# A change to a kernel

A Trainium2 kernel in raw Bass. Each change is traced through the code before it is run; then its result is given, and at the end why.

## The inputs

The reference program's inputs, by name, type and shape:

~~~text
L0_attn_x: float32 [2, 2048, 256]
L0_attn_Wqkv: float32 [768, 256]
L0_attn_Wproj: float32 [256, 256]
L0_attn_bproj: float32 [256]
L0_ffn_gate_w: float32 [8, 256]
L0_ffn_w1: float32 [8, 256, 256]
L0_ffn_w3: float32 [8, 256, 256]
L0_ffn_w2: float32 [8, 256, 256]
L1_attn_Wq: float32 [256, 256]
L1_attn_Wk: float32 [256, 256]
L1_attn_Wv: float32 [256, 256]
L1_attn_Wo: float32 [256, 256]
L1_ffn_centroid: float32 [8, 256]
L1_ffn_Wg: float32 [8, 256, 684]
L1_ffn_bg: float32 [8, 684]
L1_ffn_W1: float32 [8, 256, 684]
L1_ffn_b1: float32 [8, 684]
L1_ffn_W2: float32 [8, 684, 256]
L1_ffn_b2: float32 [8, 256]
~~~

## The kernel

This version passes the check below. Parts that the changes do not touch are left out, as marked.

~~~python
from contextlib import ExitStack
import concourse.bass as bass
from concourse import mybir
ALU = mybir.AluOpType
ACT = mybir.ActivationFunctionType
AX = mybir.AxisListType
F32 = mybir.dt.float32
BF16 = mybir.dt.bfloat16
F16 = mybir.dt.float16
I32 = mybir.dt.int32
U32 = mybir.dt.uint32
P = 128
T, C = 4096, 256
KC = C // P
NT = T // P
NB = 2
TB = NT // NB
TS = T // NB
H, D = 16, 16
E = 8
# ... lines 21 to 24 left out
NTILE = 2 * T // P + E - 1
# ... lines 26 to 28 left out
GR = 4
HR = 64
# ... lines 31 to 37 left out
NBC = 2
ds = bass.ds
class Serial:
    def __init__(self, eng, sem):
        self.eng, self.sem, self.n = eng, sem, 0
    def __call__(self, ins):
        ins.then_inc(self.sem, 1)
        self.n += 1
        self.eng.wait_ge(self.sem, self.n)
class Stage:
# ... lines 48 to 59 left out
    def sb(self, name, shape, dt=F32, side="left"):
        return self.stack.enter_context(self.nc.sbuf_tensor(f"{self.name}_{name}", shape, dt, side=side))
    def ps(self, name, shape, dt=F32):
        return self.stack.enter_context(self.nc.psum_tensor(f"{self.name}_{name}", shape, dt))
    def sem(self, name):
        self.held.append(self.nc.alloc_semaphore(f"{self.name}_{name}"))
        return self.held[-1]
    def sems(self, name, n):
        return [self.sem(f"{name}{i}") for i in range(n)]
class Step:
# ... lines 70 to 79 left out
    def again(self, eng, sem, value):
        if not isinstance(value, int) or value > 0:
            eng.wait_ge(sem, value)
# ... lines 83 to 95 left out
def constants(nc, st, k):
# ... lines 97 to 105 left out
    with Stage(nc, "cst") as s:
# ... lines 107 to 109 left out
        filled, picked, turned = s.sem("filled"), s.sem("picked"), s.sem("turned")
# ... lines 111 to 132 left out
            def _(dve):
                dve.wait_ge(filled, 6)
                dve.tensor_copy(k.lane[:, :], tmp[:, :]).then_inc(turned, 1)
                dve.tensor_copy(k.odd_rows[:, :], todd[:, :]).then_inc(turned, 1)
                dve.tensor_copy(k.lane1[:, :], tcol[:, :]).then_inc(turned, 1)
                dve.tensor_copy(k.onesb[:, :], k.ones[:, :]).then_inc(turned, 1)
                dve.wait_ge(picked, 3)
                dve.tensor_copy(k.identh[:, :], k.ident[:, :]).then_inc(turned, 1)
def transpose_squares(nc, k, name, squares, small, stream):
    N = len(squares)
    with Stage(nc, name) as s:
# ... lines 144 to 148 left out
        loaded = s.sems("loaded", N)
        sm_loaded = s.sem("sm_loaded")
        turned, sm_turned = s.sem("turned"), s.sem("smt")
        def out_of(n):
            return ps[:, n, :].rearrange("p (k c) -> p k c", k=KC)
        with nc.Block() as block:
            @block.sync
            def _(sp):
                for n, (src, _) in enumerate(squares):
                    sp.dma_start(raw[:, n, :, :], src.rearrange("(b p) c -> p b c", p=P)).then_inc(loaded[n], 16)
                for j, (src, _) in enumerate(small):
                    sp.dma_start(rawsm[:, j, :], src).then_inc(sm_loaded, 16)
                load_stream(sp)
            @block.tensor
            def _(pe):
                for n in range(N):
                    pe.wait_ge(loaded[n], 16)
                    for kk in range(KC):
                        for b in range(KC):
                            mm = pe.transpose(ps[:, n, kk * C + b * P:kk * C + (b + 1) * P],
                                              raw[:, n, b, kk * P:(kk + 1) * P], k.ident[:, :])
                    mm.then_inc(turned, 1)
                pe.wait_ge(sm_loaded, 16 * len(small))
                for j in range(len(small)):
                    for kk in range(KC):
                        mm = pe.transpose(pss[:, (j * KC + kk) * E:(j * KC + kk + 1) * E],
                                          rawsm[:, j, kk * P:(kk + 1) * P], k.ident[0:E, 0:E])
                mm.then_inc(sm_turned, 1)
            @block.vector
            def _(dve):
                stream_sums(dve)
            @block.scalar
            def _(act):
                for n, (_, dst) in enumerate(squares):
                    act.wait_ge(turned, n + 1)
                    act.activation(dst, out_of(n), ACT.Copy)
                act.wait_ge(sm_turned, 1)
                for j, (_, dst) in enumerate(small):
                    act.activation(dst, pss[:, j * KC * E:(j + 1) * KC * E].rearrange("p (k e) -> p k e", k=KC),
                                   ACT.Copy)
def tile(ap, t):
    return ap[:, ds(t, 1), :].rearrange("p a c -> p (a c)")
class Norm:
    def __init__(self, s, k):
        self.k, self.std = k, s.sb("std", [P, NT])
        self.merged, self.rooted, self.inverted = s.sem("merged"), s.sem("rooted_var"), s.sem("inverted_std")
# ... lines 195 to 209 left out
def stream_loads(nc, k, s, x, bproj):
    G = 4
    in_, b_in = s.sems("xin", NT // G), s.sem("bin")
    def sync(sp):
        xd = x.rearrange("b (p t) c -> p b t c", p=P)
        for g in range(NT // G):
            bb, t0 = g * G // TB, g * G % TB
            sp.dma_start(k.x[:, g * G:(g + 1) * G, :], xd[:, bb, t0:t0 + G, :]).then_inc(in_[g], 16)
# ... lines 218 to 225 left out
def linear_attention_in(nc, k):
    CH = BANK
    TC = CH // P
    NCH = T // CH
    SCH = NCH // NB
    with Stage(nc, "lai") as s:
# ... lines 232 to 236 left out
        kx = s.sb("kx", [P, NB, KC, C + 1])
        kxT = s.sb("kxT", [P, KC, NB * KC, P])
# ... lines 239 to 243 left out
        (start, normed, x_turned, x_out, projected, clipped, raised, phi_ready, kx_added, kx_saved, kx_turned,
         kx_out, kv_ready) = (
            s.sem(v) for v in ("start", "normed", "xturned", "xout", "projected", "clipped", "raised", "phi", "kxadded",
# ... lines 247 to 249 left out
        with nc.Block() as block:
            @block.sync
            def _(sp):
                for src, slot in k.expert_squares:
                    sp.dma_start(slot, src.rearrange("(b p) c -> p b c", p=P)).then_inc(k.experts_in, 16)
            @block.gpsimd
            def _(pool):
                pool.memset(xn[:, :, :, C:C + 1], 1.0).then_inc(start, 1)
            @block.vector
            def _(dve):
# ... lines 260 to 302 left out
                dve.tensor_tensor(k.kvd[:, :, :, 0:P].rearrange("p b k c -> p (b k) c"),
                                  psQ[:, 0, :].rearrange("p (n c) -> p n c", c=P),
                                  k.blockdiag[:, :].unsqueeze(1).to_broadcast([P, NB * KC, P]), ALU.mult)
            @block.scalar
            def _(act):
                norm.scalar(act)
                for c in range(NCH + 1):
                    if c < NCH:
                        for kk in range(KC):
                            act.wait_ge(x_turned, c * 2 + kk + 1)
                            if c >= 2:
                                act.wait_ge(projected, (c - 1) * 4)
                            act.activation(xnT[:, c % 2, kk, :], psT[:, kk, :], ACT.Copy).then_inc(x_out, 1)
                    if c:
                        for u in range(4):
                            act.wait_ge(clipped, (c - 1) * 4 + u + 1)
                            act.activation(low[:, u, :], low[:, u, :], ACT.Exp).then_inc(raised, 1)
                for cc in range(KC):
                    act.wait_ge(kx_turned, 1)
                    act.activation(kxT[:, cc, :, :].rearrange("p n c -> p (n c)"), psT[:, cc, :],
                                   ACT.Copy).then_inc(kx_out, 1)
            @block.tensor
            def _(pe):
                pe.wait_ge(start, 1)
                def turn(c):
                    pe.wait_ge(normed, (c + 1) * TC)
                    for kk in range(KC):
# ... lines 330 to 334 left out
                        mm.then_inc(x_turned, 1)
# ... lines 336 to 370 left out
                for cc in range(KC):
                    for n in range(NB * KC):
# ... lines 373 to 376 left out
                for n in range(NB * KC):
# ... lines 378 to 383 left out
def linear_attention_out(nc, k):
    NPR = NT // 2
    HH = H // KC
    with Stage(nc, "lao") as s:
# ... lines 388 to 394 left out
        (biased, multiplied, guarded, inverted, divided, o_turned, o_out, y_ready, y_added) = (
            s.sem(v) for v in ("biased", "mult", "guarded", "inverted", "div", "oturned", "oout", "y", "yadd"))
        def sums(j):
            v = psN[:, j, :, 0:KC * (P + HH)].rearrange("p t (k c) -> p t k c", k=KC)
            return v[:, :, :, 0:P].rearrange("p t k (h d) -> p t k h d", d=D), v[:, :, :, P:P + HH]
        with nc.Block() as block:
            @block.gpsimd
            def _(pool):
                for n in range(NPR):
                    x = k.x[:, 2 * n:2 * n + 2, :]
                    pool.tensor_tensor(x, x, k.bproj[:, :].unsqueeze(1).to_broadcast([P, 2, C]),
                                       ALU.add).then_inc(biased, 1)
            @block.tensor
            def _(pe):
                for st in range(NPR + 2):
                    if st < NPR:
# ... lines 411 to 413 left out
                        for q in range(2):
                            t = 2 * n + q
                            for kk in range(KC):
                                mm = pe.matmul(psN[:, n % 2, q, kk * (P + HH):(kk + 1) * (P + HH)],
                                               k.qT[:, kk, t * P:(t + 1) * P], k.kvd[:, t // TB, kk, :],
# ... lines 419 to 441 left out
            def _(act):
                for n in range(NPR):
                    act.wait_ge(o_turned, n + 1)
                    if n >= 2:
                        act.wait_ge(y_ready, n - 1)
                    act.activation(oT[:, n % 2, :, :, :].rearrange("p k q c -> p (k q c)"), psT[:, n % 2, :],
                                   ACT.Copy).then_inc(o_out, 1)
            @block.vector
            def _(dve):
                for st in range(NPR + 3):
                    if st < NPR:
                        n = st
                        num, d = sums(n % 2)
# ... lines 455 to 472 left out
                                          k.x[:, 2 * n:2 * n + 2, :], ALU.add).then_inc(y_added, 1)
                    if st >= 3:
                        n = st - 3
                        dve.wait_ge(y_added, n + 1)
                        for t in range(2 * n, 2 * n + 2):
                            dve.bn_stats(k.st6[:, t, :], k.x[:, t, :])
def route(nc, k, name, layer, gateT, x, meanwhile=None):
    with Stage(nc, name) as s:
        G, R, GW = 4, 8, 32
        area = s.sb("area", [P, (R + 10) * C])
        xn = area[:, 0:R * C].rearrange("p (r c) -> p r c", c=C)
        xnT = area[:, R * C:(R + 8) * C].rearrange("p (r k c) -> p r k c", r=2, k=KC)
        LT = s.sb("LT", [P, P])
        gate = s.sb("gate", [P, KC, GW])
# ... lines 487 to 495 left out
        normed, turned, x_out, scored, scores_out, logits, csq_ready = (
            s.sem(v) for v in ("normed", "turned", "xout", "scored", "scoresout", "logits", "csq"))
        stored = s.sems("stored", R // G)
# ... lines 499 to 503 left out
        m1, m2, c1, row, row2 = (s.sb(v, [P, NT]) for v in ("m1", "m2", "c1", "row", "row2"))
        p12 = s.sb("p12", [P, NT, 2])
        w12 = s.sb("w12", [P, NT, 2])
        hi, lo, dstv = (s.sb(v, [P, NT, 2]) for v in ("hi", "lo", "dstv"))
# ... lines 508 to 522 left out
        raw, pad, big = (area[:, at + n * NTILE:at + (n + 1) * NTILE] for n in range(3))
        assert at + 3 * NTILE <= (R + 10) * C
        chain, soft, softed, sums_asked, sums_ready, matched, hot, weighted, tab_added = (
            s.sem(v) for v in ("chain", "soft", "softed", "asked", "sums", "matched", "hot", "weighted", "tabadd"))
        squares = k.expert_squares if layer == 0 else []
        gate_clear, gate_in = s.sem("gateclear"), s.sem("gatein")
        w_turned, w_out = s.sem("wturned"), s.sem("wout")
# ... lines 530 to 534 left out
        with nc.Block() as block:
            @block.sync
            def _(sp):
                for g in range(NT // G):
                    j = g % (R // G)
                    sp.wait_ge(normed, (g + 1) * G)
                    sp.dma_start(xn_d[:, g * G:(g + 1) * G, :], xn[:, j * G:(j + 1) * G, :]).then_inc(stored[j], 16)
                if meanwhile:
                    meanwhile(sp)
                for j in range(R // G):
                    sp.wait_ge(stored[j], 16 * (NT // R))
            @block.scalar
            def _(act):
# ... lines 548 to 563 left out
                if layer == 0:
# ... lines 565 to 585 left out
            def _(pool):
                pool.memset(gate[:, :, :], 0.0).then_inc(gate_clear, 1)
            @block.tensor
            def _(pe):
# ... lines 590 to 618 left out
                if layer == 1:
# ... lines 620 to 648 left out
            def _(dve):
# ... lines 650 to 660 left out
                ser(dve.tensor_scalar(desc[:, :], k.lane[:, 0:E], -1.0, float(E), ALU.mult, ALU.add))
                if layer == 1:
# ... lines 663 to 667 left out
                if layer == 0:
# ... lines 669 to 675 left out
                else:
                    ser(dve.tensor_tensor(xsq[:, :], k.rstd[:, :], k.rstd[:, :], ALU.mult))
                    ser(dve.scalar_tensor_tensor(xsq[:, :], xsq[:, :], float(C), k.mv[:, :, 1], ALU.mult, ALU.mult))
# ... lines 679 to 696 left out
                if layer == 0:
# ... lines 698 to 715 left out
                ser(dve.tensor_scalar(nf[:, :], incl[:, NT - 1, :], float(P - 1), None, ALU.add))
# ... lines 717 to 721 left out
                ser(dve.tensor_scalar(first[:, :], first[:, :], float(P), None, ALU.mult))
# ... lines 723 to 726 left out
                for j, one in enumerate((one1, one2)):
                    ser(dve.tensor_tensor(work[:, :, :], one[:, :, :], pos[:, :, :], ALU.mult))
                    ser(dve.tensor_reduce(dstv[:, :, j], work[:, :, :], AX.X, ALU.add))
                flat = dstv[:, :, :].rearrange("p t j -> p (t j)")
                ser(dve.tensor_copy(pi[:, :], flat))
                ser(dve.tensor_scalar(pj[:, :], pi[:, :], 7, None, ALU.logical_shift_right))
                ser(dve.tensor_copy(hi[:, :, :].rearrange("p t j -> p (t j)"), pj[:, :]))
                ser(dve.tensor_scalar(pj[:, :], pi[:, :], P - 1, None, ALU.bitwise_and))
                ser(dve.tensor_copy(lo[:, :, :].rearrange("p t j -> p (t j)"), pj[:, :]))
                ser(dve.tensor_scalar(row[:, :], k.lane[:, 0:NT], k.lane_row[:, 0:1], 1.0, ALU.add, ALU.add))
                ser(dve.tensor_copy(dstv[:, :, 0], row[:, :]))
                ser(dve.tensor_scalar(dstv[:, :, 1], row[:, :], float(T), None, ALU.add))
                for j in range(R // G):
                    dve.wait_ge(stored[j], 16 * (NT // R))
                def wide(ap, n, width):
                    v = ap[:, n * PG // 2:(n + 1) * PG // 2, :].rearrange("p t j -> p (t j)")
                    return v.unsqueeze(2).to_broadcast([P, PG, width])
                def lanes(width):
                    return k.lane[:, 0:width].unsqueeze(1).to_broadcast([P, PG, width])
                for n in range(NPG):
# ... lines 747 to 749 left out
                    dve.tensor_tensor(hiEq[:, r, :, :], lanes(NTILE), wide(hi, n, NTILE),
                                      ALU.is_equal).then_inc(matched, 1)
                    dve.tensor_tensor(oneLo[:, r, :, :], lanes(P), wide(lo, n, P), ALU.is_equal)
                    dve.wait_ge(matched, n + 1)
                    dve.tensor_tensor(oneHi[:, r, :, 0, :], hiEq[:, r, :, :], wide(dstv, n, NTILE),
# ... lines 755 to 758 left out
                ser(dve.tensor_scalar(tes[:, :], tes[:, :], float(E - 1), None, ALU.min))
                ser(dve.tensor_copy(k.tile_expert[:, :], tes[0:1, :]))
                dve.wait_ge(tab_added, NPG)
                ser(dve.tensor_copy(k.wgt[:, :], psTab[:, NTILE:2 * NTILE]))
                ser(dve.tensor_copy(raw[:, :], psTab[:, 0:NTILE]))
                ser(dve.tensor_scalar(pad[:, :], raw[:, :], 0.0, None, ALU.is_equal))
                ser(dve.tensor_scalar(big[:, :], k.odd_rows[:, 0:NTILE], k.lane1[:, 0:1], None, ALU.add))
                ser(dve.tensor_tensor(big[:, :], big[:, :], pad[:, :], ALU.mult))
                ser(dve.tensor_scalar(pad[:, :], pad[:, :], float(2 * T + 1), -1.0, ALU.mult, ALU.add))
                ser(dve.tensor_tensor(raw[:, :], raw[:, :], pad[:, :], ALU.add))
                ser(dve.tensor_tensor(raw[:, :], raw[:, :], big[:, :], ALU.add))
                ser(dve.tensor_copy(k.dst[:, :], raw[:, :]))
                ser(dve.tensor_scalar(k.tok[:, :], k.dst[:, :], T - 1, None, ALU.bitwise_and))
def slot_transfers(pool, k, xg, y, got, put, x_turned, y_done):
    LAG = GR + 2
    for at in range(NTILE + LAG):
        if at < NTILE:
            t, g = at, at % GR
            if t >= GR:
                pool.wait_ge(got[g], t // GR * 16)
                pool.wait_ge(x_turned, t - GR + 1)
            pool.indirect_dma_start(xg[:, g, :], None, k.xn_d,
                                    bass.IndirectOffsetOnAxis(k.tok[:, t:t + 1].bitcast(U32), 0)).then_inc(got[g], 16)
        if at >= LAG:
            t, j = at - LAG, at % 2
            if t >= 2:
# ... lines 785 to 791 stand in the diff
    with Stage(nc, "ex0") as s:
        xg = s.sb("xg", [P, GR, C])
        xT = s.sb("xT", [P, 2, KC, P])
        sg = s.sb("sg", [P, 2, F0])
# ... lines 796 to 802 left out
        (x_turned, x_out, h_ready, gated, h_done, h_turned, h_out, y_ready, y_done) = (
            s.sem(v) for v in ("xturned", "xout", "hready", "gated", "hdone", "hturned", "hout", "yready",
                               "ydone"))
        got, put = s.sems("got", GR), s.sems("put", 2)
        AR = 4
        piece = s.sb("piece", [P, AR, AC])
        piece_in, piece_seen = s.sems("piecein", AR), s.sem("pieceseen")
        BP = 96
        rows = s.sb("biasrows", [BP, NBC, E * F1 // BP])
        rows_in, cleared = s.sem("rowsin"), s.sem("cleared")
        assert NAC == NTILE + 1
        with nc.Block() as block:
            @block.sync
            def _(sp):
                flat = [w.rearrange("e c f -> (e c f)").rearrange("(p n) -> p n", p=P) for w in k.wgu_src]
                for n, w in enumerate(k.w1_src):
                    sp.dma_start(k.w1_raw[:, n, :, :], w.rearrange("(b p) c -> p b c", p=P)).then_inc(k.w1_in, 16)
                sp.dma_start(k.cent_raw[:, :], k.cent_src).then_inc(k.w1_in, 16)
                for n, b in enumerate(k.b_src):
                    sp.dma_start(rows[:, n, :], b.rearrange("e f -> (e f)").rearrange("(p n) -> p n", p=BP)).then_inc(rows_in, 16)
                for n in range(NAC):
                    if n >= AR:
                        sp.wait_ge(piece_seen, n - AR + 1)
                    m = n % (NAC // 3)
                    sp.dma_start(piece[:, n % AR, :], flat[n // (NAC // 3)][:, m * AC:(m + 1) * AC]).then_inc(
                        piece_in[n % AR], 16)
            @block.gpsimd
            def _(pool):
                slot_transfers(pool, k, xg, y, got, put, x_turned, y_done)
            @block.tensor
            def _(pe):
                for st in steps(pe, NTILE, 8, 3):
                    eh, ey = (pe.value_load(k.tile_expert[0:1, ds(st.tile(lag), 1)], min_val=0, max_val=E - 1)
                              if st.on(lag) else None for lag in (1, 3))
                    if st.on(0):
                        t, g, j = st.tile(0), st.slot(0, GR), st.slot(0, 2)
                        pe.wait_ge(got[g], st.lap(0, GR) * 16 + 16)
                        st.again(pe, x_out, t - 1)
                        for kk in range(KC):
                            mm = pe.transpose(psX[:, j, kk * P:(kk + 1) * P], xg[:, g, kk * P:(kk + 1) * P],
                                              k.ident[:, :])
                        mm.then_inc(x_turned, 1)
# ... lines 845 to 861 left out
                    if st.on(3):
                        t, j = st.tile(3), st.slot(3, 2)
                        pe.wait_ge(h_out, t + 1)
                        st.again(pe, y_done, t - 1)
# ... lines 866 to 871 left out
            def _(act):
                for st in steps(act, NTILE, 8, 2):
                    if st.on(0):
                        t, j = st.tile(0), st.slot(0, 2)
                        act.wait_ge(x_turned, t + 1)
# ... lines 877 to 891 left out
            def _(dve):
# ... lines 893 to 895 left out
                dve.tensor_reduce(k.amax[0:BP, NAC:NAC + NBC], rows[:, :, :], AX.X, ALU.max, apply_absolute_value=True)
                for st in steps(dve, NTILE, 4, 1):
# ... lines 898 to 906 left out
                    if st.on(1):
                        t, j = st.tile(1), st.slot(1, 2)
                        dve.wait_ge(y_ready, t + 1)
                        st.again(dve, put[j], st.lap(1, 2) * 16)
                        dve.tensor_scalar(y[:, j, :], psY[:, j, 0:C], k.wgt[:, ds(t, 1)], None,
                                          ALU.mult).then_inc(y_done, 1)
                a = (NAC - 1) % AR
                dve.wait_ge(piece_in[a], ((NAC - 1) // AR + 1) * 16)
                dve.tensor_reduce(k.amax[:, NAC - 1:NAC], piece[:, a, :], AX.X, ALU.max,
                                  apply_absolute_value=True).then_inc(piece_seen, 1)
def combine(nc, k, name, x_out_dram):
    G = 4
    R = 4
    with Stage(nc, name) as s:
        y = s.sb("y", [P, R, 2, G, C])
        got, paired, added, out_sem = s.sems("got", R), s.sem("paired"), s.sem("added"), s.sem("out")
        y0 = k.y_d[0:2 * T, :].rearrange("(n p t) c -> p n t c", p=P, n=2)
        with nc.Block() as block:
            @block.sync
            def _(sp):
                for g in range(NT // G):
                    if g >= R:
                        sp.wait_ge(added, g - R + 1)
                    for n in range(2):
                        sp.dma_start(y[:, g % R, n, :, :], y0[:, n, g * G:(g + 1) * G, :]).then_inc(got[g % R], 16)
            @block.vector
            def _(dve):
                for g in range(NT // G):
                    x = k.x[:, g * G:(g + 1) * G, :]
                    dve.wait_ge(got[g % R], (g // R + 1) * 32)
                    dve.tensor_tensor(y[:, g % R, 0, :, :], y[:, g % R, 0, :, :], y[:, g % R, 1, :, :],
                                      ALU.add).then_inc(paired, 1)
                    dve.wait_ge(paired, g + 1)
                    dve.tensor_tensor(x, x, y[:, g % R, 0, :, :], ALU.add).then_inc(added, 1)
            @block.scalar
            def _(act):
                for g in range(NT // G):
                    act.wait_ge(added, g + 1)
                    bb, t0 = g * G // TB, g * G % TB
                    act.dma_start(x_out_dram[:, bb, t0:t0 + G, :], k.x[:, g * G:(g + 1) * G, :]).then_inc(out_sem, 16)
                act.wait_ge(out_sem, 16 * (NT // G))
def combine_and_log_map(nc, k):
    with Stage(nc, "lm") as s:
        sp_ = k.tangents
        junk = s.sb("junk", [P, 2, C])
        R = 4
        y = s.sb("y", [P, R, 2, 4, C])
        std = s.sb("std", [P, NT])
        got, paired, added, x_stored, merged, rooted_var, inverted = (
            s.sems("got", R), s.sem("paired"), s.sem("added"), s.sem("xstored"), s.sem("merged"), s.sem("rootedvar"),
            s.sem("inverted"))
        rows = k.y_d[0:2 * T, :].rearrange("(n p t) c -> p n t c", p=P, n=2)
        s2, y0, a, am, b, d, f = (s.sb(v, [P, NT]) for v in ("s2", "y0", "a", "am", "b", "d", "f"))
        normed, clipped, squared, chain, asked, rooted = (
            s.sem(v) for v in ("normed", "clipped", "squared", "chain", "asked", "rooted"))
        G = 4
        w1_turned = s.sem("w1turned")
# ... lines 964 to 966 left out
        topped, spread, scales_made = s.sem("topped"), s.sem("spread"), s.sem("scalesmade")
        with nc.Block() as block:
            @block.tensor
            def _(pe):
                pe.wait_ge(k.w1_in, 16 * 5)
                for n in range(4):
                    for kk in range(KC):
                        for b in range(KC):
                            mm = pe.transpose(psW[:, n, kk * C + b * P:kk * C + (b + 1) * P],
                                              k.w1_raw[:, n, b, kk * P:(kk + 1) * P], k.ident[:, :])
                    mm.then_inc(w1_turned, 1)
                for kk in range(KC):
                    mm = pe.transpose(psC[:, kk * E:(kk + 1) * E], k.cent_raw[:, kk * P:(kk + 1) * P],
                                      k.ident[0:E, 0:E])
                mm.then_inc(w1_turned, 1)
                pe.wait_ge(topped, 1)
                for n in range(3):
                    mm = pe.transpose(psA[0:1, 0, n * P:(n + 1) * P], top[:, n:n + 1], k.ident[:, :])
                mm.then_inc(spread, 1)
                pe.wait_ge(scales_made, 1)
                pe.matmul(psA[:, 1, 0:5], k.ones[0:1, :], five[:, :], start=True, stop=True).then_inc(spread, 1)
            @block.vector
            def _(dve):
# ... lines 990 to 999 left out
                ser(dve.scalar_tensor_tensor(most[:, 2:3], most[:, 0:1], float(C), most[:, 2:3], ALU.mult, ALU.add))
# ... lines 1001 to 1013 left out
                for g in range(NT // G + 1):
                    if g < NT // G:
                        dve.wait_ge(paired, g + 1)
                        ser(dve.tensor_tensor(group(k.x, g), group(k.x, g), y[:, g % R, 0, :, :], ALU.add))
                        dve.sem_inc(added, 1)
# ... lines 1019 to 1037 left out
                ser(dve.tensor_scalar(y0[:, :], s2[:, :], 1.0, EPS, ALU.add, ALU.add))
                dve.sem_inc(asked, 1)
                dve.wait_ge(rooted, 1)
                ser(dve.tensor_scalar(a[:, :], y0[:, :], 1.0 + EPS, None, ALU.max))
                ser(dve.tensor_scalar(am[:, :], a[:, :], 1.0, None, ALU.subtract))
                ser(dve.scalar_tensor_tensor(b[:, :], a[:, :], 1.0, am[:, :], ALU.add, ALU.mult))
                ser(dve.tensor_tensor(y0[:, :], y0[:, :], a[:, :], ALU.subtract))
                ser(dve.tensor_tensor(d[:, :], y0[:, :], y0[:, :], ALU.mult))
# ... lines 1046 to 1056 left out
                ser(dve.tensor_copy(sp_[:, :, 0], y0[:, :]))
# ... lines 1058 to 1062 left out
            def _(act):
                for n, dst in enumerate(k.w1_dst):
                    act.wait_ge(w1_turned, n + 1)
                    act.activation(dst, psW[:, n, :].rearrange("p (k c) -> p k c", k=KC), ACT.Copy,
                                   scale=QS if n < 2 else 1.0)
                act.wait_ge(w1_turned, 5)
                act.activation(k.cent[:, :, :], psC[:, 0:KC * E].rearrange("p (k e) -> p k e", k=KC), ACT.Copy)
# ... lines 1070 to 1082 left out
                act.activation(y0[:, :], y0[:, :], ACT.Sqrt).then_inc(rooted, 1)
# ... lines 1084 to 1093 left out
            def _(pool):
                for g in range(NT // G):
                    pool.wait_ge(got[g % R], (g // R + 1) * 32)
                    pool.tensor_tensor(y[:, g % R, 0, :, :], y[:, g % R, 0, :, :], y[:, g % R, 1, :, :],
                                       ALU.add).then_inc(paired, 1)
            @block.sync
            def _(sp):
                for g in range(NT // G + 2):
                    if g < NT // G:
                        if g >= R:
                            sp.wait_ge(added, g - R + 1)
                        for n in range(2):
                            sp.dma_start(y[:, g % R, n, :, :], rows[:, n, g * G:(g + 1) * G, :]).then_inc(got[g % R], 16)
                    if g >= 2:
                        sp.wait_ge(added, g - 1)
                        sp.dma_start(k.x2_t[:, (g - 2) * G:(g - 1) * G, :],
                                     k.x[:, (g - 2) * G:(g - 1) * G, :]).then_inc(x_stored, 16)
                sp.wait_ge(x_stored, 16 * (NT // G))
def stacked_heads(nc, k):
    HP2 = H // 2
    ROW = 2 * D
    R = 4
    CLIP = 5.0 * QS
    with Stage(nc, "sh") as s:
# ... lines 1118 to 1127 left out
        (start, turned, vT_out, qk_ready, v_ready, v_out, clipped, squared, summed, rooted, led, high, low, stacked,
         st_turned, evac_dve, evac_act) = (
            s.sem(n) for n in ("start", "turned", "vTout", "qk", "vr", "vout", "clipped", "squared", "summed", "rooted",
                               "led", "high", "low", "stacked", "stturned", "evacd", "evaca"))
        got = s.sems("got", R)
        def part(buf, j, a):
            return buf[:, j, :, a:a + D]
        def stack_out(dst, st, n):
            t, j = st.tile(4), st.slot(4, 2)
            return dst[:, :, ds(t * P, P)], psS[:, j, n, :].rearrange("p (h t) -> p h t", h=HP2)
        with nc.Block() as block:
            @block.sync
            def _(sp):
                for st in steps(sp, NT, R, 0):
                    t, j = st.tile(), st.slot(0, R)
                    st.again(sp, turned, t - R + 1)
                    sp.dma_start(v[:, j, :], tile(k.x, t)).then_inc(got[j], 16)
            @block.gpsimd
            def _(pool):
                pool.memset(stq[:, :, :, :], 0.0).then_inc(start, 1)
                pool.memset(stk[:, :, :, :], 0.0).then_inc(start, 1)
                pool.wait_ge(start, 2)
                pool.memset(stk[:, :, :, ROW:ROW + 1], KONE).then_inc(start, 1)
            @block.tensor
            def _(pe):
                pe.wait_ge(start, 3)
                pe.sem_inc(st_turned, 1)
                for st in steps(pe, NT, 4, 4):
                    if st.on(0):
                        t, j = st.tile(), st.slot(0, R)
                        pe.wait_ge(got[j], st.lap(0, R) * 16 + 16)
# ... lines 1159 to 1257 left out
def attention(nc, k):
# ... lines 1259 to 1262 left out
    ROW = 2 * D
# ... lines 1264 to 1270 left out
    HB = HK // 2
    pieces = [(e, n, m) for e in range(E) for n in range(3) for m in range(2)]
    assert len(pieces) == NSP * HPAIR
    with Stage(nc, "at") as s:
# ... lines 1275 to 1287 left out
        (scored, raised, weighed, v_ready, o_out, maxed, reduced, k_ready, shift_in, shifted, x_turned, x_free, chain,
         divided, start) = (
            s.sem(n) for n in ("scored", "raised", "weighed", "vready", "oout", "maxed", "reduced", "kready", "shiftin",
                               "shifted", "xturned", "xfree", "chain", "divided", "start"))
        w_high, w_low = s.sem("whigh"), s.sem("wlow")
        raw_in, w_out = s.sems("rawin", SR), s.sems("wout", SR)
# ... lines 1294 to 1321 left out
        with nc.Block() as block:
# ... lines 1323 to 1347 left out
            def _(sp):
                def take_raw(c):
# ... lines 1350 to 1352 left out
                    src, dst = k.wgu_src[n][e, :, :], raw(c)
                    if n < 2:
                        src = src[m * P:(m + 1) * P, :]
                    else:
                        src = src[m * HB * HP:(m + 1) * HB * HP, :].rearrange("(n p) c -> p n c", p=HP)
                        dst = dst.rearrange("p (n c) -> p n c", c=C)
                    sp.dma_start(dst, src).then_inc(raw_in[c % SR], 16)
                def put_parts(c):
# ... lines 1361 to 1363 left out
                    if n < 2:
                        dst = k.wgu_d[e, m, :, n * 2 * F1:(n + 1) * 2 * F1]
                    else:
                        dst = k.w2_d[e, :, :, m * HB * C:(m + 1) * HB * C]
                        src = src.rearrange("p (h c) -> p h c", h=2)
                    sp.dma_start(dst, src).then_inc(w_out[c % SR], 16)
                for p in range(NPAIR):
                    sp.wait_ge(x_free, x_use["shift", p, 0] + 1)
                    for hh in range(2):
                        row = hh * HR + ROW
# ... lines 1374 to 1387 left out
            def _(pe):
# ... lines 1389 to 1429 left out
                def turn_shift(p):
# ... lines 1431 to 1434 left out
                    pe.transpose(psX[:, :].bitcast(F16)[0:ST, 0:P], shift[:, :, :].rearrange("p h t -> p (h t)"),
                                 k.identh[:, :]).then_inc(x_turned, 1)
                def turn_out(p, y):
# ... lines 1438 to 1441 left out
                    mm.then_inc(x_turned, 1)
# ... lines 1443 to 1470 left out
            def _(act):
                act.sem_inc(raised, 2)
                for u in range(NPAIR * ST * 2):
                    act.wait_ge(scored, u + 1)
                    act.wait_ge(weighed, u + 1)
                    act.activation(pexp[:, u % 6, :], psS[:, u % 2, :], ACT.Exp,
                                   scale=D ** -0.5 / (QS * QS)).then_inc(raised, 1)
            @block.vector
            def _(dve):
# ... lines 1480 to 1494 left out
                def make_shift(p):
                    dve.wait_ge(reduced, (p + 1) * ST)
                    if p:
                        dve.wait_ge(x_turned, x_use["shift", p - 1, 0] + 1)
# ... lines 1499 to 1504 left out
                def put_shift(p):
                    dve.wait_ge(x_turned, x_use["shift", p, 0] + 1)
# ... lines 1507 to 1509 left out
                def take_out(p, y):
                    dve.wait_ge(weighed, 6 + (p * ST + ST - 2 + y + 1) * 2)
                    if p:
                        dve.wait_ge(x_turned, x_use["out", p - 1, y] + 1)
                    dve.tensor_copy(oT[:, y, :], psO[:, y, :]).then_inc(o_out, 1)
                def divide(p, y):
                    dve.wait_ge(x_turned, x_use["out", p, y] + 1)
# ... lines 1517 to 1560 left out
def attention_out(nc, k, meanwhile):
    G = 4
    u = k.x
    NG, NPR, XR = NT // G, NT // 2, 4
    with Stage(nc, "ao") as s:
# ... lines 1566 to 1572 left out
        (turned, oT_out, u_ready, u_out, squared, chain, asked, done_act, scaled, clipped, led, added) = (
            s.sem(v) for v in ("turned", "oTout", "uready", "uout", "squared", "chain", "asked", "doneact", "scaled",
                               "clipped", "led", "added"))
        x2_in = s.sems("x2in", XR)
        with nc.Block() as block:
            @block.sync
            def _(sp):
                for n in range(NG):
                    if n == XR:
                        meanwhile(sp)
                    if n >= XR:
                        sp.wait_ge(added, n - XR + 1)
                    sp.dma_start(x2[:, n % XR, :, :], k.x2_t[:, n * G:(n + 1) * G, :]).then_inc(x2_in[n % XR], 16)
# ... lines 1586 to 1607 left out
            def _(dve):
# ... lines 1609 to 1636 left out
                for n in range(NG + 1):
# ... lines 1638 to 1644 left out
                    if n:
# ... lines 1646 to 1650 left out
                        dve.tensor_tensor(part, part, x2[:, m % XR, :, 1:C], ALU.add).then_inc(added, 1)
# ... lines 1652 to 1655 left out
                dve.wait_ge(added, NG)
# ... lines 1657 to 1688 left out
                act.wait_ge(asked, 3)
                act.activation(s2[:, :], s2[:, :], ACT.Sqrt).then_inc(done_act, 1)
def load_experts(sp, k, a, experts):
    for e in experts:
        sp.dma_start(k.wgu[:, e, :, :, :, :].rearrange("p k n h c -> p k (n h c)"),
                     k.wgu_d[e, :, :, :].rearrange("k p c -> p k c")).then_inc(k.w_in[e], 16)
        sp.dma_start(k.w2h[:, e, :, :, :].rearrange("p h n c -> p h (n c)"), k.w2_d[e, :, :, :]).then_inc(k.w_in[e], 16)
def experts1(nc, k, a):
    G2 = 2 * HW
    with Stage(nc, "ex1") as s:
        xg = s.sb("xg", [P, GR, C])
        xT = s.sb("xT", [P, 2, 2, KC, P], F16)
        sg = s.sb("sg", [P, HG, HW])
        BR = 2
# ... lines 1703 to 1711 left out
        HB = HK // 2
        (x_turned, x_high, x_out, h_ready, gated, h_done, h_turned, hl_high, hr_high, hl_out, hr_out,
         y_ready, y_added, y_done, added) = (
            s.sem(v) for v in ("xturned", "xhigh", "xout", "hready", "gated", "hdone", "hturned", "hlhigh", "hrhigh",
                               "hlout", "hrout", "yready", "yadded", "ydone", "added"))
        parts = [(kk, x, w) for kk in range(KC) for x, w in ((0, 0), (0, 1), (1, 0))]
        y_parts = [(g, x, w) for g in range(HK) for x, w in ((0, 0), (0, 1), (1, 0))]
        bias_in, b2_in = s.sems("biasin", BR), s.sems("b2in", BR)
        got, put = s.sems("got", GR), s.sems("put", 2)
        with nc.Block() as block:
            @block.gpsimd
            def _(pool):
                slot_transfers(pool, k, xg, y, got, put, x_turned, y_done)
            @block.sync
            def _(sp):
                for st in steps(sp, NTILE, 4, 2):
                    if st.on(0):
                        t, r = st.tile(0), st.slot(0, BR)
                        e = sp.value_load(k.tile_expert[0:1, ds(t, 1)], min_val=0, max_val=E - 1)
                        if isinstance(t, int) and t < BR:
                            sp.wait_ge(got[t], 16)
                        st.again(sp, h_done, (t - BR + 1) * HG)
                        for n, w in enumerate(("L1_ffn_bg", "L1_ffn_b1")):
                            sp.dma_start(bias[:, r, :, n, :], a[w][ds(e, 1), :].rearrange(
                                "a (g c) -> (a g) c", g=HG).partition_broadcast(P)).then_inc(bias_in[r], 16)
                    if st.on(2):
                        t, r = st.tile(2), st.slot(2, BR)
                        e = sp.value_load(k.tile_expert[0:1, ds(t, 1)], min_val=0, max_val=E - 1)
                        st.again(sp, y_added, t - BR + 1)
                        sp.dma_start(b2[:, r, :], a["L1_ffn_b2"][ds(e, 1), :].rearrange("a c -> (a c)").partition_broadcast(
                            P)).then_inc(b2_in[r], 16)
            @block.tensor
            def _(pe):
                for e in range(E):
                    pe.wait_ge(k.w_in[e], 16 * 2)
                for st in steps(pe, NTILE, 4, 3):
                    if st.on(0):
                        t, g, j = st.tile(0), st.slot(0, GR), st.slot(0, 2)
                        pe.wait_ge(got[g], st.lap(0, GR) * 16 + 16)
                        st.again(pe, x_out, t - 1)
                        for kk in range(KC):
                            mm = pe.transpose(psX[:, j, kk * P:(kk + 1) * P], xg[:, g, kk * P:(kk + 1) * P],
                                              k.ident[:, :])
                        mm.then_inc(x_turned, 1)
                    if st.on(1):
# ... lines 1757 to 1759 left out
                        for n in range(HG):
                            st.again(pe, added, t * HG - HG + n + 1)
# ... lines 1762 to 1789 left out
            def _(act):
                for st in steps(act, NTILE, 8, 3):
                    if st.on(0):
                        t, j = st.tile(0), st.slot(0, 2)
                        act.wait_ge(x_turned, t + 1)
# ... lines 1795 to 1797 left out
                    if st.on(1):
                        t = st.tile(1)
                        for n in range(HG):
                            act.wait_ge(added, t * HG + n + 1)
# ... lines 1802 to 1811 left out
                    if st.on(3):
                        t, j = st.tile(3), st.slot(3, 2)
                        act.wait_ge(y_added, t + 1)
                        act.activation(y[:, j, :], y[:, j, :], ACT.Copy, scale=k.wgt[:, ds(t, 1)]).then_inc(y_done, 1)
            @block.vector
            def _(dve):
                for st in steps(dve, NTILE, 4, 3):
                    for n in range(HG + 1):
                        if st.on(1):
# ... lines 1821 to 1824 left out
                            if n < HG:
                                dve.wait_ge(h_ready, t * HG + n + 1)
                                hb = bias[:, st.slot(1, BR), n, :, :]
                                dve.scalar_tensor_tensor(hb, psH[:, n, 0:G2].rearrange("p (n c) -> p n c", n=2),
                                                         k.w_scale[:, 1:2], hb, ALU.mult, ALU.add).then_inc(added, 1)
# ... lines 1830 to 1848 left out
                    if st.on(3):
                        t, j = st.tile(3), st.slot(3, 2)
                        dve.wait_ge(y_ready, t + 1)
                        st.again(dve, put[j], st.lap(3, 2) * 16)
# ... lines 1853 to 1855 left out
def program(nc, a, out):
    k = Consts()
    top = Stage(nc, "top")
    with top:
# ... lines 1860 to 1863 left out
        k.cent = top.sb("cent", [P, KC, E])
        k.tok = top.sb("tok", [P, NTILE], I32)
        k.dst = top.sb("dst", [P, NTILE], I32)
        k.wgt = top.sb("wgt", [P, NTILE])
        k.w_scale = top.sb("w_scale", [P, 5])
        k.tile_expert = top.sb("tile_expert", [1, NTILE], I32)
        k.lane_row = top.sb("lane_row", [P, 1])
        lane_rows(nc, k)
        k.xn_d = nc.dram_tensor("normed", [T, C], F32).ap()
        k.y_d = nc.dram_tensor("expert_rows", [2 * T + 2 * P, C], F32).ap()
        k.x2_d = nc.dram_tensor("stream", [T, C], F32).ap()
        k.wgu_src = [a["L1_ffn_Wg"], a["L1_ffn_W1"], a["L1_ffn_W2"]]
        k.b_src = [a["L1_ffn_bg"], a["L1_ffn_b1"]]
        k.w2_d = nc.dram_tensor("w2halves", [E, HP, 2, HK * C], F16).ap()
        k.wgu_d = nc.dram_tensor("halves", [E, KC, P, 4 * F1], F16).ap()
        k.x2_t = k.x2_d.rearrange("(p t) c -> p t c", p=P)
        l1w, l1r = Stage(nc, "l1w"), Stage(nc, "l1r")
        l1w.__enter__()
# ... lines 1882 to 1884 left out
        k.cent_raw = l1r.sb("cent", [E, C])
        k.w1_in = l1r.sem("w1in")
        res = Stage(nc, "res")
        with res:
# ... lines 1889 to 1891 left out
            with l0:
# ... lines 1893 to 1900 left out
                k.experts_in = l0.sem("expertsin")
# ... lines 1902 to 1905 left out
                with Stage(nc, "la") as la:
                    k.qT = la.sb("qT", [P, KC, T])
                    k.kvd = la.sb("kvd", [P, NB, KC, P + H // KC])
                    linear_attention_in(nc, k)
                    linear_attention_out(nc, k)
                wide = Stage(nc, "wide")
                wide.__enter__()
                k.tangents = wide.sb("x", [P, NT, C], side="right")
                k.w1o = wide.sb("wo", [P, KC, C], side="right")
                k.w1_src, k.cent_src = [a[f"L1_attn_W{n}"] for n in "qkvo"], a["L1_ffn_centroid"]
                k.w1_dst = [k.w1qkv[:, :, i * C:(i + 1) * C] for i in range(3)] + [k.w1o[:, :, :]]
                route(nc, k, "rt0", 0, k.gate, k.x)
# ... lines 1918 to 1921 left out
        with Stage(nc, "l1c") as lc:
            k.QT = lc.sb("QT", [P, H // 2, T], F16, side="right")
            k.KT = lc.sb("KT", [P, H // 2, T], F16, side="right")
            stacked_heads(nc, k)
            l1w.close()
            attention(nc, k)
        k.wgu = wide.sb("wgu", [P, E, KC, 2, 2, F1], F16, side="right")
        k.w2h = wide.sb("w2h", [HP, E, 2, HK, C], F16, side="right")
        k.w_in = wide.sems("win", E)
        attention_out(nc, k, lambda sp: load_experts(sp, k, a, range(E // 2)))
        route(nc, k, "rt1", 1, k.cent, k.x, lambda sp: load_experts(sp, k, a, range(E // 2, E)))
        experts1(nc, k, a)
        combine(nc, k, "cb1", out.rearrange("b (p t) c -> p b t c", p=P))
        wide.close()
def lane_rows(nc, k):
    with Stage(nc, "tb") as s:
        with nc.Block() as block:
            @block.vector
            def _(dve):
                dve.tensor_scalar(k.lane_row[:, :], k.lane1[:, :], float(NT), None, ALU.mult)
# ... lines 1942 to 1944 left out
def kernel(**inputs):
# ... lines 1946 to 1950 left out
    for name in INPUTS:
        array = np.ascontiguousarray(inputs[name])
        arrays["in_" + name] = array
        args[name] = nc.dram_tensor("in_" + name, array.shape, mybir.dt.from_np(array.dtype), kind="ExternalInput").ap()
    out = nc.dram_tensor("out", (NB, TS, C), F32, kind="ExternalOutput").ap()
# ... lines 1956 to 1958 left out
~~~

## The check

Each version is built for the chip and then run in the instruction-level simulator with its race detector on. The run must end, and the outputs must be finite and agree with the reference within bounds. A version can fail by a data race, a semaphore race, a deadlock, NaN or inf, wrong values, a read of memory that it has not written, or a refusal by the build. The simulator fills memory that was never written with NaN and refuses most reads of bytes that still belong to an earlier tile.

## Change 1, to the kernel above

~~~diff
--- before.py
+++ after.py
@@ -785,7 +785,7 @@
                 pool.wait_ge(put[j], t // 2 * 16)
             pool.wait_ge(y_done, t + 1)
             pool.indirect_dma_start(k.y_d, bass.IndirectOffsetOnAxis(k.dst[:, t:t + 1].bitcast(U32), 0), y[:, j, :],
-                                    None).then_inc(put[j], 16)
+                                    None, compute_op=ALU.add).then_inc(put[j], 16)
     for j in range(2):
         pool.wait_ge(put[j], 16 * ((NTILE + 1 - j) // 2))
 def experts0(nc, k):
~~~

### Trace

1. The diff has one hunk, in `slot_transfers`. The scatter of `y[:, j, :]` into `k.y_d` gains `compute_op=ALU.add`. It touches the DRAM tensor `k.y_d` (`expert_rows`, [2T + 2P, C] = [8448, 256] F32), source slot j, index column `k.dst[:, t:t + 1]` and semaphore `put[j]`. Shapes, waits and increments are unchanged. Both `experts0` and `experts1` call the function.

2. Legality. The scatter is issued by `pool.indirect_dma_start`. The Trainium skill's DMA page ties per-element accumulate to GpSimd's software descriptors, which is the queue used here. Source and destination are both F32, so no cast is involved. No illegal operand shows in the line.

3. Counts. NTILE = 2*4096/128 + 7 = 71 and LAG = 6, so `at` runs 0..76. At `at = 6`, t = 0 and j = 0: no put wait, `y_done >= 1`, then scatter. At `at = 7`, t = 1 and j = 1. At `at = 8`, t = 2 waits `put[0] >= 16`. A middle trip, t = 40, waits `put[0] >= 320`, all twenty earlier even scatters. The last, t = 70, waits `put[0] >= 560`, thirty-five even scatters. The tail waits `put[0] >= 16*36 = 576` and `put[1] >= 16*35 = 560`. These totals match the unchanged increments, so the change starves no wait.

4. Do two accumulates in flight touch one row? At most the latest even and odd scatters are open together. Real slots have destinations derived from `dstv`: `row + 1` style values for choice 0 and the same plus T for choice 1, so a distinct row for each token and choice. Padding starts at raw = 0: `pad` = 1, then becomes 2T + 1 - 1 = 2T, and `big` adds `k.odd_rows` plus `k.lane1`. The result is a row at or above 2T. The filling of `odd_rows` is left out; its name and the 2P spare rows fit a separate P-row area for odd tiles. Under that reading, a repeated padding row recurs only at equal parity, where the put wait orders it. Within one scatter the lane term separates partitions. The visible lines show no collision.

5. Who reads `k.y_d` afterwards? `combine_and_log_map` reads `k.y_d[0:2 * T, :]` in its own block, after the tail waits have drained both put semaphores. The layer 1 scatter comes after that stage has consumed its loads through `got`. Thus the destination read added to the scatter meets no evident open access from the other layer.

6. What does the first accumulate add to? A plain scatter overwrites all real rows; an accumulate reads the destination row, adds, and writes it. Creation is `k.y_d = nc.dram_tensor("expert_rows", ...)`, an internal tensor without input data. Printed uses are the scatter and the two combine reads. No printed line clears it, and the passing version has no need of a clear, as each real row is written once per layer before being read. The omitted lines cannot all be inspected, but nothing printed points to such an initial write.

7. Follow t = 0, at layer 0. `y[:, 0, :]` holds the finite product of `psY` and `k.wgt`. The destination rows have never been written and hold the simulator's NaN fill. NaN plus a finite value is NaN, and that is stored. After t = 70 every real row is NaN. The combine loads them as `y[:, g % R, n, :, :]`; Pool adds the two halves, Vector adds the result into `k.x`, and NaN moves into the norm, the routing and the output.

8. Had the tensor begun as zeros, layer 0 would be right, but `experts1` uses the same `k.y_d`. Each row would then be layer 0's row plus layer 1's, and `combine` would add a stale contribution to `out`. That would be finite and wrong. So even a zero start gives no correct result.

9. Weighing. Races and hangs are unsupported: put waits and counts stand. The certain fault on every schedule is the add onto unwritten DRAM in layer 0, arising at the first scatter and seen as NaN in the loaded expert rows. It could instead be reported as an unwritten read; the stale layer sum ranks below both. The forecast is NaN.

Verdict before the run: it produces NaN or inf (chance of passing: 3 in 100).

### Result

The version produced NaN or inf.

~~~text
NonfiniteError: expert_rows has 131072 nan elements, 100%
~~~

## Trying a fix

Steps 6 to 8 found this. The 131072 NaN elements of `expert_rows` equal one combine load, 128 * 4 * 256, all built on unwritten rows. The repair tried here zeroes all 8448 rows before each layer's scatters; clearing once would leave step 8's stale sum.

~~~diff
--- before.py
+++ after.py
@@ -789,5 +789,24 @@
     for j in range(2):
         pool.wait_ge(put[j], 16 * ((NTILE + 1 - j) // 2))
+def clear_rows(nc, k, name):
+    W = 6
+    N = (2 * T + 2 * P) // (P * W)
+    assert N * P * W == 2 * T + 2 * P
+    with Stage(nc, name) as s:
+        zeros = s.sb("zeros", [P, W, C])
+        filled, cleared = s.sem("filled"), s.sem("cleared")
+        rows = k.y_d.rearrange("(p n) c -> p n c", p=P)
+        with nc.Block() as block:
+            @block.gpsimd
+            def _(pool):
+                pool.memset(zeros[:, :, :], 0.0).then_inc(filled, 1)
+            @block.sync
+            def _(sp):
+                sp.wait_ge(filled, 1)
+                for n in range(N):
+                    sp.dma_start(rows[:, n * W:(n + 1) * W, :], zeros[:, :, :]).then_inc(cleared, 16)
+                sp.wait_ge(cleared, 16 * N)
 def experts0(nc, k):
+    clear_rows(nc, k, "cl0")
     with Stage(nc, "ex0") as s:
         xg = s.sb("xg", [P, GR, C])
@@ -1695,4 +1714,5 @@
         sp.dma_start(k.w2h[:, e, :, :, :].rearrange("p h n c -> p h (n c)"), k.w2_d[e, :, :, :]).then_inc(k.w_in[e], 16)
 def experts1(nc, k, a):
+    clear_rows(nc, k, "cl1")
     G2 = 2 * HW
     with Stage(nc, "ex1") as s:
~~~

Eleven stores of six rows per partition cover 66 * 128 = 8448 rows, padding included, and the wait for 176 ends each clear before any accumulate. Real rows then hold zero plus one product per layer. The 6 KiB tile is freed before the expert stage allocates more. The remaining risks are the left-out `Stage` code, whose cleanup likely fits a short stage, and a race report between accumulates that the NaN hid; distinct rows speak against it. Chance of passing: 87 in 100.

The patched version passed the check.

The run confirms that zeroing `expert_rows` before both expert stages passes with the accumulate kept; it was not run on a chip. The fault is cured, though each add to a real row now lands on zero and stores what a plain scatter would. `cl0` and `cl1` were not tested apart. The forecast guessed at left-out `Stage` code. The order from SP's last wait in `clear_rows` to Pool's first accumulate also rests on the end of the block and stage, whose code is not printed.

## Why change 1 failed

The deciding rule is from the Trainium skill's DMA page: an accumulate reads its destination and writes it later. The destination is therefore an input of the scatter and needs defined contents. In the original kernel the plain scatter overwrote every real row, so the old contents never mattered.

A chip would be harmed too: layer 0 would add onto whatever DRAM held, and layer 1 onto layer 0's rows.

The trace in hindsight. Steps 6 and 7 decided it. The result settles step 9's doubt, since NaN was reported in data and no unwritten read was refused. The waits recount correctly: 320, 560, then 576 and 560 at the tail.

Step 4 rested on the omitted fills of `odd_rows` and `lane1`. Step 7's spread into the sum of the halves, `k.x`, norm, routing and output was not run, because the check stopped at `expert_rows`.

Step 8's second fault is met in the patched version by the clear in `experts1`. No run had only that clear missing, and the run of change 1 stopped before layer 1, so the stale sum itself was not seen.

To carry over. When a DMA write changes from overwrite to accumulate, find what gives every destination row that is later read its starting value, and check that this write has completed before the first add. Check also whether a later reuse of the tensor adds onto old results.
